# Rescheduling the key and value transposes of the window groups within each block of steps

A Trainium2 kernel in Tile, reviewed for correctness before it was run.

## The reference

~~~python
import numpy as np
import jax
import jax.numpy as jnp
def _softmax(x, axis=-1):
    return jax.nn.softmax(x, axis=axis)
def _gelu(x):
    return jax.nn.gelu(x, approximate=True)
def _silu(x):
    return jax.nn.silu(x)
def _sigmoid(x):
    return jax.nn.sigmoid(x)
def _layernorm(x, axis=-1, eps=1e-05):
    m = jnp.mean(x, axis=axis, keepdims=True)
    v = jnp.var(x, axis=axis, keepdims=True)
    return (x - m) / jnp.sqrt(v + eps)
def _scatter_add(tgt, idx, src, axis=0):
    return tgt.at[idx].add(src)
def _segment_sum(src, seg, n):
    return jax.ops.segment_sum(src, seg, n)
kernel_name = 'mk_gnn_preln_d1_gnn_r8_1a4c0d'
def setup_inputs(seed: int=0):
    np.random.seed(seed)
    _w = jnp.asarray
    def _rec_inputs():
        import jax
        import jax.numpy as jnp
        _gk = jax.random.key(seed)
        x = -0.0005121 + 1.001 * jax.random.normal(jax.random.fold_in(_gk, 1), (6250, 64), jnp.float32)
        _s = jax.random.randint(jax.random.fold_in(_gk, 2), (100000,), 0, 6250, jnp.int32)
        _d = jax.random.randint(jax.random.fold_in(_gk, 3), (100000,), 0, 6250, jnp.int32)
        _loop = jnp.arange(6250, dtype=jnp.int32)
        src = jnp.concatenate([_s, _d, _loop])
        dst = jnp.concatenate([_d, _s, _loop])
        _o = jnp.argsort(dst, stable=True)
        src = src[_o]
        dst = dst[_o]
        edge_attr_64 = -8.16379e-05 + 0.999858 * jax.random.normal(jax.random.fold_in(_gk, 12), (206250, 64), jnp.float32)
        return (x, src, dst, edge_attr_64)
    x, src, dst, edge_attr_64 = _rec_inputs()
    def _L0_gnn_setup():
        import jax, jax.numpy as jnp
        import numpy as np
        N_NODES = 6250
        N_EDGES = 200000
        HID = 64
        key = jax.random.key(seed)
        ks = jax.random.split(key, 8)
        node_feat = jax.random.normal(ks[0], (N_NODES, HID), dtype=jnp.float32)
        edge_feat = jax.random.normal(ks[1], (N_EDGES, HID), dtype=jnp.float32)
        src = jax.random.randint(ks[2], (N_EDGES,), 0, N_NODES, dtype=jnp.int32)
        dst = jax.random.randint(ks[3], (N_EDGES,), 0, N_NODES, dtype=jnp.int32)
        s1 = 1.0 / np.sqrt(HID)
        s2 = 1.0 / np.sqrt(2 * HID)
        W1 = jax.random.uniform(ks[4], (HID, 2 * HID), jnp.float32, -s1, s1)
        b1 = jax.random.uniform(ks[5], (2 * HID,), jnp.float32, -s1, s1)
        W2 = jax.random.uniform(ks[6], (2 * HID, HID), jnp.float32, -s2, s2)
        b2 = jax.random.uniform(ks[7], (HID,), jnp.float32, -s2, s2)
        return {'node_feat': node_feat, 'edge_feat': edge_feat, 'src': src, 'dst': dst, 'W1': W1, 'b1': b1, 'W2': W2, 'b2': b2}
    _L0_gnn_all = _L0_gnn_setup()
    _L0_gnn_in = {k: v for k, v in _L0_gnn_all.items() if k in ('W1', 'b1', 'W2', 'b2')}
    del _L0_gnn_all
    return {'x': x, 'src': src, 'dst': dst, 'edge_attr_64': edge_attr_64, 'L0_gnn_W1': _L0_gnn_in['W1'], 'L0_gnn_b1': _L0_gnn_in['b1'], 'L0_gnn_W2': _L0_gnn_in['W2'], 'L0_gnn_b2': _L0_gnn_in['b2']}
def reference(x, src, dst, edge_attr_64, L0_gnn_W1, L0_gnn_b1, L0_gnn_W2, L0_gnn_b2):
    import jax
    import jax.numpy as jnp
    def _L0_gnn_ref(node_feat, edge_feat, src, dst, W1, b1, W2, b2):
        import jax, jax.numpy as jnp
        import numpy as np
        N_NODES = 6250
        N_EDGES = 200000
        HID = 64
        msg = node_feat[src] + edge_feat
        agg = jax.ops.segment_sum(msg, dst, num_segments=node_feat.shape[0])
        h = jax.nn.relu(agg @ W1 + b1)
        return h @ W2 + b2
    h = jnp.maximum(_layernorm(x, axis=-1), 0.0)
    x = x + _L0_gnn_ref(h, edge_attr_64, src, dst, L0_gnn_W1, L0_gnn_b1, L0_gnn_W2, L0_gnn_b2)
    return x
_drawn_inputs = setup_inputs
def setup_inputs(seed=0):
    import zlib
    import numpy as np
    out = dict(_drawn_inputs(seed))
    spreads = {}
    factors = {'L0_gnn_b1': 7.07, 'L0_gnn_b2': 3.761}
    for name, (base, spread) in spreads.items():
        noise = np.random.default_rng([zlib.crc32(name.encode()), seed]).standard_normal(out[name].shape)
        drawn = base * np.exp(spread * noise) if base else spread * noise
        out[name] = jnp.asarray(drawn.astype(out[name].dtype))
    for name, factor in factors.items():
        out[name] = (out[name] * factor).astype(out[name].dtype)
    return out
~~~

## The kernel before

This version passed the check below.

Parts that the change does not touch are left out, as marked.

~~~python
from contextlib import ExitStack
import concourse.bass as bass
import concourse.tile as tile
from concourse import mybir
from concourse.bass import ds
from concourse.masks import make_identity
from concourse._compat import with_exitstack
F32 = mybir.dt.float32
BF16 = mybir.dt.bfloat16
I32 = mybir.dt.int32
I16 = mybir.dt.int16
U8 = mybir.dt.uint8
F8 = mybir.dt.float8e5
F32R = mybir.dt.float32r
AF = mybir.ActivationFunctionType
OP = mybir.AluOpType
AX = mybir.AxisListType
PSUM = bass.MemoryType.PSUM
P = 128
N = 6250
E = 206250
D = 64
HID = 128
EPS = 1e-5
NP = 126
J = 8
G = -(-E // (P * J))
GN = 256
GB = 2
W = 42
CN = 42
JQ = 4
JP = 3
CT = JQ * JP
CE = CT * P
CQ = JP * P
QS = (0, 9, 20, 24)
WQ = 18
QP = 32
assert WQ <= QP and JQ * QP == 128 and QS[-1] + WQ == CN
WR = 64
WR_BITS = 6
ACOLS = N + W + WR
GP = 18
GA = G - GP
EA = GA * P * J
JL = 4
assert (E - (G - 1) * P * J) <= P * JL and J % JL == 0
HI = 49
LO_BITS = 7
DST_BITS = 13
V = 3
SLOTS = 127
NX = 14
BT = 84
BN = V * BT
NW = 23
SB = 3
ST = 6
STEPS = BT // ST
FRESH = 10
SC = ST * V
TURNS = (1, 8, 12)
TURN = ((0, "k"), (1, "0"), (2, "1"), (2, "v"), (3, "p"))
SPLITS = (7, 8, 9)
CLEARS = (61, 47, 33, 19, 14)
SECOND = (6, 7, 8, 9, 10, 11, 15)
PART = (0, 0, 10, 10, 20, 20, 30, 30, 40, 40, HI)
CHUNKS = ((7, 7), (11, 11), (13, 13))
FIRST_CHUNKS = ((7, 7), (10, 10), (13, 13))
LAST_CHUNKS = ((3, 3), (7, 7), (10, 10))
TAKE = 0
PLACE = 3
GROUPS = (1, 3)
LAST_GROUPS = (1, 5, 9, 12)
LAYERS = {11: 2, 5: 1}
EARLY = 7
EARLY_PARTS = {9: (0, 8), 10: (8, 20), 11: (20, 28), 12: (28, 41), 13: (41, HI)}
BY_VECTOR = 24
LAST = 0
MORE = V * LAST
assert NW % 2 or not MORE
PAIR = 2 * ST
WPC = 64
TILES = NW * BT + LAST
NWIN = TILES - NX
NS = NWIN * V
IC = -(-NWIN // P)
PC = -(-IC // 2)
FAR = 16383
NC = NS // CN
CV = CN // V
assert NC * CN == NS and BN % CN == 0 and CV * V == CN and NX == CV
RC = P // JQ
NT = -(-NC // RC)
L1 = 256
NR = GN * P * J // L1 // P
Q1 = 64
QA = Q1 + P
assert Q1 % 32 == 0 and Q1 + 96 <= GA < QA
DUMP = N + 2
A8 = 8
WS = 4
WL = 2
WE = 4
MARK = 0x4300
DIGIT_BITS = 0x4200
ONE = 0x3c
TOP = 0x60
HOTS = 2
EB = 36
HT = 18
R = 7 * EB
assert EB % HT == 0 and HT % ST == 0 and 32 * WS == P and 32 * WL >= HI and STEPS % 2 == 0 and FRESH % 2 == 0
HEAD_US = 1.7
STEP_US = 1.04
GATHER_US = 2.0
WORDS_US = 1.7
LAND_US = 4.0
NEED_P = N - 31 * GP - 6
OPENING_US = 8.0
@with_exitstack
def gnn_kernel(ctx: ExitStack, tc: tile.TileContext, x, src_t, dst_t, dst_g, edge, w1, b1, w2, b2, out):
    nc = tc.nc
    start = [b * BN - (NX * V if b > SB else 0) for b in range(NW + 1)] + [NS] * (MORE > 0)
    while start[-1] < N:
        start.append(min(start[-1] + BN, N))
    NB = len(start) - 1
    pairs = [(start[b + 1] - start[b]) // 2 for b in range(NB)]
    assert max(pairs) == NP and 2 * sum(pairs) == N and start[NW] + MORE == NS
    def nodes(b):
        return start[b + 1] - start[b] + (MORE if b == NW - 1 else 0)
    def columns_of_block(b):
        return BN + (MORE if b == NW - 1 else 0)
    def block_of(n):
        b = min(n // STEPS, NW - 1)
        return b, n - b * STEPS
    consts = ctx.enter_context(tc.tile_pool(name="consts", bufs=1))
    dram = ctx.enter_context(tc.tile_pool(name="dram", bufs=1, space=bass.MemoryType.DRAM))
    ps = ctx.enter_context(tc.tile_pool(name="ps", bufs=2, space=PSUM))
    work = ctx.enter_context(tc.tile_pool(name="work", bufs=2))
    small = ctx.enter_context(tc.tile_pool(name="small", bufs=1))
    table = dram.tile([HI * P, D], F32, name="table")
    packed = dram.tile([QA * P * J, 1], I32, name="packed")
    packed_1 = dram.tile([(Q1 + 1) * P * J, 1], I32, name="packed_1")
    agg = consts.tile([P, ACOLS], F32, name="sums")
    h2 = consts.tile([P, HI, 2 * D], F32R, name="h2")
    kq = consts.tile([P, 2, R, 2, 2], BF16, name="kq")
    kv = consts.tile([P, R, 2, 2], BF16, name="kv")
    hotb = consts.tile([P, HOTS, HT, (WS + WL) * A8], I32, name="hotb")
    late = ctx.enter_context(tc.tile_pool(name="late", bufs=1))
    pools = [tc.tile_pool(name=n, bufs=1, reuse_waits="tile") for n in ("lists", "other")]
    pr = pools[0].__enter__()
    order = tc.manual_schedule()
    order.__enter__()
    firsts_i = small.tile([P, NR], I32, name="firsts_i")
    nc.sync.dma_start(firsts_i.unsqueeze(2), dst_g.rearrange("q h (r k) -> q (h r) k", k=L1)[:, :, 0:1])
    src = pr.tile([P, GA * J], I32, name="src")
    dstn = pr.tile([P, 2, P * J], I32, name="dstn")
    dst_rows = dst_g.rearrange("q h k -> (q h) k")
    nc.scalar.dma_start(src[:, :Q1 * J], src_t[:, :Q1 * J])
    nc.sync.dma_start(dstn[:Q1 + 1, 0], dst_rows[:Q1 + 1])
    firstp_i = small.tile([1, GP + GA % 2], I32, name="firstp_i")
    nc.scalar.dma_start(firstp_i.rearrange("o (q h k) -> o q h k", h=2, k=1),
                        dst_g[GA // 2:G // 2, :, 0:1].unsqueeze(0))
    xl = consts.tile([P, HI, D], F32, tag="x", name="xl")
    nc.gpsimd.memset(xl[:, HI - 1, :], 0.0)
    thirds = [(0, 16), (16, 32), (32, HI)]
    def load_x(k, queue):
        h0, h1 = thirds[k]
        h1 = min(h1, HI - 1)
        queue.dma_start(xl[:, h0:h1, :], x[h0 * P:h1 * P, :].rearrange("(h l) d -> l h d", l=P))
    nc.sync.dma_start(xl[:N % P, HI - 1, :], x[N - N % P:, :])
    load_x(0, nc.sync)
    load_x(1, nc.sync)
    zero = small.tile([P, 1], F32, name="zero")
    nc.vector.memset(zero, 0.0)
    starts = small.tile([1, NT * RC], F32, name="starts")
    nc.vector.memset(starts, 0.0)
    ones = consts.tile([P, P], F32, name="ones")
    nc.vector.memset(ones, 1.0)
    onesb = small.tile([P, P], BF16, name="onesb")
    nc.vector.memset(onesb, 1.0)
    minus = small.tile([P, P], BF16, name="minus")
    nc.vector.memset(minus, -1.0)
    fixed = hotb[96:].bitcast(U8)
    nc.gpsimd.memset(fixed[:, :, :, :P], ONE)
    nc.gpsimd.memset(fixed[:, :, :, P:], TOP)
    root = small.tile([P, 1], F32, name="root")
    nc.scalar.activation(root, zero, AF.Sqrt)
    HW = V * P
    iota_hw = small.tile([P, IC + 1], F32, name="iota_hw")
    nc.gpsimd.iota(iota_hw, pattern=[[HW, IC + 1]], base=0, channel_multiplier=0,
                   allow_small_or_imprecise_dtypes=True)
    iota_v = pr.tile([P, P], F32, name="iota_v")
    nc.gpsimd.iota(iota_v, pattern=[[V, P]], base=-HW, channel_multiplier=0,
                   allow_small_or_imprecise_dtypes=True)
    nfirst = small.tile([P, IC], F32, name="nfirst")
    nc.gpsimd.iota(nfirst, pattern=[[HW, IC]], base=0, channel_multiplier=V,
                   allow_small_or_imprecise_dtypes=True)
    shift = consts.tile([P, 2 * P], F32, name="shift")
# ... lines 202 to 204 left out
    iota = consts.tile([P, WR], F32, name="iota")
    nc.gpsimd.iota(iota, pattern=[[1, WR]], base=0, channel_multiplier=0,
                   allow_small_or_imprecise_dtypes=True)
    iota_a = consts.tile([P, A8], BF16, name="iota_a")
    nc.gpsimd.iota(iota_a, pattern=[[4, A8]], base=P, channel_multiplier=0,
                   allow_small_or_imprecise_dtypes=True)
    iota_w = consts.tile([P, WE], BF16, name="iota_w")
    nc.gpsimd.iota(iota_w, pattern=[[1, WE]], base=P, channel_multiplier=0,
                   allow_small_or_imprecise_dtypes=True)
    edge_w = small.tile([P, 4], F32, name="edge_w")
    for k, of in enumerate((1.0 - W, 0.5, WQ - 0.5)):
        nc.gpsimd.memset(edge_w[:, k:k + 1], of)
    needed = small.tile([1, GP], F32, name="needed")
    nc.gpsimd.iota(needed, pattern=[[31, GP]], base=NEED_P, channel_multiplier=0,
                   allow_small_or_imprecise_dtypes=True)
    begins_i = pr.tile([P, NC], I32, name="begins_i")
    nc.gpsimd.iota(begins_i, pattern=[[CV, NC]], base=P, channel_multiplier=-1)
    row_e = small.tile([1, JQ], F32, name="row_e")
    nc.gpsimd.iota(row_e, pattern=[[CQ, JQ]], base=0, channel_multiplier=0, allow_small_or_imprecise_dtypes=True)
    row_n = small.tile([1, RC, JQ], F32, name="row_n")
# ... lines 225 to 227 left out
    iota_q = small.tile([P, CQ], I16, name="iota_q")
    nc.gpsimd.iota(iota_q, pattern=[[CN, CQ]], base=CN - 1, channel_multiplier=0)
    select = consts.tile([P, W], F32, name="select")
# ... lines 231 to 237 left out
    below = small.tile([P, P], BF16, name="below")
    nc.gpsimd.affine_select(below, onesb, pattern=[[1, P]], compare_op=OP.is_gt, fill=0.0,
                            base=0, channel_multiplier=-1)
    srcl = pr.tile([P, 2, P, J], I32, name="srcl")
# ... lines 242 to 246 left out
    inside = small.tile([P, PC + 1], F32, name="inside")
    nc.vector.memset(inside, 0.0)
    bank = ps.tile([P, 512], F32, name="bank", bufs=1)
    nc.vector.memset(bank, 0.0)
    begins = small.tile([P, NC], F32, name="begins")
    nc.vector.tensor_scalar(begins_i, begins_i, P - 1, None, op0=OP.bitwise_and)
    nc.vector.tensor_scalar(begins, begins_i, 0, None, op0=OP.is_equal)
    identb = consts.tile([P, P], BF16, name="identb")
    nc.vector.tensor_copy(identb, ident)
    firsts = small.tile([P, NR], F32, name="firsts")
    nc.vector.tensor_copy(firsts, firsts_i)
    from_hw = pr.tile([P, NR, IC + 1], BF16, name="from_hw")
    nc.vector.tensor_tensor(from_hw, firsts.unsqueeze(2).to_broadcast([P, NR, IC + 1]),
                            iota_hw.unsqueeze(1).to_broadcast([P, NR, IC + 1]), op=OP.is_ge)
    n_hw = small.tile([P, NR], F32, name="n_hw")
    nc.vector.tensor_reduce(n_hw, from_hw, AX.X, OP.add)
    rest = small.tile([P, NR], F32, name="rest")
    nc.vector.scalar_tensor_tensor(rest, n_hw, -float(HW), firsts, op0=OP.mult, op1=OP.add)
    in_hw = pr.tile([P, NR, IC], BF16, name="in_hw")
    nc.vector.tensor_tensor(in_hw, from_hw[:, :, :IC], from_hw[:, :, 1:], op=OP.subtract)
    less = pr.tile([P, NR, P], BF16, tag="less", name="less")
    nc.vector.tensor_tensor(less, rest.unsqueeze(2).to_broadcast([P, NR, P]),
                            iota_v.unsqueeze(1).to_broadcast([P, NR, P]), op=OP.is_lt)
    pf = ps.tile([P, IC], F32, tag="po", name="pf", bufs=1)
# ... lines 271 to 273 left out
    row = small.tile([P, IC], F32, name="row")
    nc.vector.tensor_scalar(row, pf, float(P * NR - 1), 0.0, op0=OP.add, op1=OP.max)
    row_i = small.tile([P, IC], I32, name="row_i")
    nc.vector.tensor_copy(row_i, row)
    middle = small.tile([P, IC], F32, name="middle")
    nc.vector.tensor_scalar(middle, row, float(L1), float(L1 // 2), op0=OP.mult, op1=OP.add)
    nhalf = small.tile([P, IC], F32, name="nhalf")
    nc.vector.tensor_scalar(nhalf, nfirst, -1.0, 0.5, op0=OP.mult, op1=OP.add)
    def gather(rows, source, index, op=OP.bypass):
        nc.gpsimd.indirect_dma_start(out=rows, out_offset=None, in_=source,
                                     in_offset=bass.IndirectOffsetOnAxis(ap=index, axis=0), compute_op=op)
    limit = small.tile([P, IC], F32, name="limit")
    nc.gpsimd.memset(limit[:, :4], float(Q1 * P * J))
    nc.gpsimd.memset(limit[:, 4:], float(EA))
    first = small.tile([P, IC, 2], F32, name="first")
    first_i = small.tile([P, IC], I32, name="first_i")
    rows_of = {}
    def fetch_row(i):
        at = rows_at + i * L1 if i < 11 else squares_at + (i - 11) * L1
        rows_of[i] = agg[:, at:at + L1].bitcast(I32)
        gather(rows_of[i], dst_g.rearrange("q h (r k) -> (q h r) k", k=L1), row_i[:, i:i + 1])
# ... lines 295 to 303 left out
    rel = consts.tile([P, NT * RC, JQ, JP], BF16, name="rel")
    dst_p = consts.tile([P, GP, J], I32, name="dst_p")
    rel_p = dst_p.bitcast(F32)
    base_i = consts.tile([1, GP], I32, name="base_i")
    row2 = small.tile([P, GP], F32, name="row2")
    starts_i = small.tile([1, NC], I32, name="starts_i")
    cols = small.tile([P, NT + 1], F32, name="cols")
    cols_i = small.tile([P, NT], I32, name="cols_i")
    known = {}
    def chunk_starts(c0, c1, tag="po", bufs=1):
        px = ps.tile([P, GN], F32, tag=tag, name="pstart", bufs=bufs)
        for i in range(IC):
            a, z = max(-(-i * P // CV), c0), min(-(-(i + 1) * P // CV), c1)
            if a < z:
                nc.tensor.matmul(px[:1, a - c0:z - c0], first[:, i, 0:1], begins[:, a:z], start=True, stop=True)
        known["s", c0] = px
    def chunk_rows(c0, c1):
        px = known.pop(("s", c0))
        s = starts[:, c0:c1]
        nc.vector.tensor_scalar(s, px[:1, :c1 - c0], float(G * P * J - CE), None, op0=OP.min)
        nc.vector.tensor_copy(starts_i[:, c0:c1], s)
    def chunk_quarters(t0, t1):
        n = (t1 - t0) * RC
        assert n <= JP * RC
        quarters = late.tile([P, JP * RC, JQ], F32, tag="dstq", bufs=2, name="quarters")[0:1, :n]
# ... lines 329 to 331 left out
    def chunk_columns(t0, t1, tag="po", bufs=1):
        px = ps.tile([P, NT + 1], F32, tag=tag, name="pcols", bufs=bufs)
# ... lines 334 to 348 left out
    def fetch_dst(t):
        dsts[t] = late.tile([P, CQ], I32, tag="dstq", bufs=2, name="dstq")
# ... lines 351 to 357 left out
    def chunk_turn(t):
        relq = known.pop(("n", t)).rearrange("r (p k) -> r k p", k=JP)
        pt = ps.tile([P, JP, P], F32, tag="po", name="pdst", bufs=1)
# ... lines 361 to 367 left out
    for b in range(NW):
        c0 = start[b] // CN
        c1 = c0 + nodes(b) // CN
        units += [(b, c, min(c1 - c, GB), i) for i, c in enumerate(range(c0, c1, GB))]
    assert sum(unit[2] for unit in units) == NC
    of_block = [[u for u, unit in enumerate(units) if unit[0] == b] for b in range(NW)]
    first_edges = {}
    def load_chunk(u, k):
# ... lines 376 to 383 left out
        if k < n:
            feats[u][k] = work.tile([P, CT, D], F32, name="feat", bufs=4)
# ... lines 386 to 392 left out
    def chunk_hot(u):
        _, c, n, _ = units[u]
        hot_of[u] = work.tile([P, GB, CT, WQ], F32, tag="hotf", name="hotf")
# ... lines 396 to 399 left out
    def chunk_sum(u, c):
        _, _, n, i = units[u]
        at = (i * GB + c) * D
        for k in range(JP):
            for q in range(JQ):
                j = q * JP + k
                nc.tensor.matmul(bank[q * QP:q * QP + WQ, at:at + D], hot_of[u][:, c, j, :], feats[u][c][:, j, :],
                                 start=(k == 0), stop=(k == JP - 1))
        for k in range(c, c + 1 if c < n - 1 else GB):
            load_chunk(u + 2, k)
    def take_sums(b):
# ... lines 411 to 431 left out
    def tiles_of(g):
        return J if g < G - 1 else JL
    to_add = []
    done_at = [0] * G
# ... lines 436 to 514 left out
    def src_turn(k):
        a, z = parts[k]
        nc.scalar.activation(srcf[:, a * J:z * J], src[:, a * J:z * J], AF.Copy)
        pts[k] = ps.tile([P, J, P], F32, tag="pc", name="psrc")
# ... lines 519 to 539 left out
    firstp = small.tile([1, GP], F32, name="firstp")
    nc.vector.tensor_copy(firstp, firstp_i[:, GA % 2:])
    pe = ps.tile([P, GP], F32, tag="po", name="pe", bufs=1)
# ... lines 543 to 554 left out
    w1s = consts.tile([P, HID], F32, name="w1s")
    nc.sync.dma_start(w1s[:D, :], w1)
    nc.sync.dma_start(w1s[D:, :], w1)
    w2s = consts.tile([HID, D], F32, name="w2s")
    nc.sync.dma_start(w2s, w2)
    b1s = consts.tile([HID, 1], F32, name="b1s")
    nc.sync.dma_start(b1s, b1.rearrange("(p o) -> p o", o=1))
    b2s = consts.tile([NP, D], F32, name="b2s")
    nc.sync.dma_start(b2s, b2.partition_broadcast(NP))
    src_p = consts.tile([P, GP * J], I32, name="src_p")
# ... lines 565 to 570 left out
    src_copy(1)
    def table_rows(index, tmp):
        nc.vector.tensor_scalar(tmp, index, LO_BITS, None, op0=OP.logical_shift_right)
        nc.vector.tensor_scalar(index, index, P - 1, None, op0=OP.bitwise_and)
        nc.vector.scalar_tensor_tensor(index, index, float(HI), tmp, op0=OP.mult, op1=OP.add)
    def find_groups():
        nc.vector.tensor_scalar(base_i, row2[0:1, :], 0.0, float(N - 1), op0=OP.max, op1=OP.min)
        nc.vector.tensor_tensor(rel_p, dst_p, row2.unsqueeze(2).to_broadcast([P, GP, J]), op=OP.subtract)
    words_of = {}
    def fetch_words(i0, n, p, index):
        words_of[i0] = late.tile([P, 2, P], I32, name="words", bufs=2)
        for i in range(n):
            gather(words_of[i0][:p, i, :], packed_1[:, :] if i0 < 4 else packed[:, :], index[i])
    def fetch_pair(i0):
        n = min(2, IC - i0)
        fetch_words(i0, n, P, [first_i[:, i:i + 1] for i in range(i0, i0 + n)])
    unpacked = {}
    def unpack(i0, n, p, base, checked):
        words = words_of.pop(i0)[:p, :n]
        code = late.tile([P, 3, 2, 2, P], I16, name="code")
        both = code[:p, 0, :, :n]
        low = words.bitcast(I16).rearrange("p i (s o) -> p i s o", o=2)[..., 0]
        node = late.tile([P, 2, P], I32, name="node")[:p, :n]
        near = late.tile([P, 2, P], I16, name="near")[:p, :n]
        other = late.tile([P, 2, P], I16, name="other")[:p, :n]
# ... lines 596 to 621 left out
    def turn_keys(i, p):
        code = unpacked[i]
        pk = ps.tile([P, 512], F32, tag="pv", name="pk").rearrange("s (q i k) -> s q i k", q=2, k=2)
# ... lines 625 to 628 left out
    def turn_values(i, p):
        code = unpacked.pop(i)
        pw = ps.tile([P, 512], F32, tag="po", name="pw", bufs=1)[:, :2 * P].rearrange("s (i k) -> s i k", k=2)
# ... lines 632 to 640 left out
    def key_copies(i, q, cols):
        pk = turned["k", i] if q == 0 else turned.pop(("k", i))
        for a, n, at in in_ring(cols):
            nc.scalar.activation(
# ... lines 645 to 660 left out
    def unpack_pair(i0):
        n = min(2, IC - i0)
        return unpack(i0, n, P, nfirst[:, i0:i0 + n], min(P, NWIN - i0 * P) if n == 1 else P)
    SX = (SB + 1) * BT - NX
    def columns(i):
# ... lines 666 to 668 left out
    second_n = consts.tile([1, NX], I32, name="second_n")
    second_b = small.tile([NX, 1], F32, name="second_b")
    flags = {}
    def second_ends():
        ends = small.tile([P, IC + 1], F32, name="ends")
        nc.vector.memset(ends[:, IC:], float(EA))
        nc.vector.tensor_scalar(ends[:, :IC], first[:, :, 0], float(EA), None, op0=OP.min)
        pn = ps.tile([P, IC], F32, tag="po", name="pnext", bufs=1)
# ... lines 677 to 679 left out
    def second_flags():
        ends, pn = flags["ends"], flags.pop("next")
        flag = small.tile([P, IC], BF16, name="flag")
        nc.vector.scalar_tensor_tensor(flag, pn, -float(SLOTS), ends[:, :IC], op0=OP.add, op1=OP.is_gt)
        flags["flag"] = flag
    def second_ranks():
        flag = flags["flag"]
        prk = ps.tile([P, IC], F32, tag="po", name="prk", bufs=1)
# ... lines 688 to 692 left out
    def second_picks():
        flag, ends, prk = flags["flag"], flags["ends"], flags.pop("rank")
        fl = small.tile([P, 4, IC], F32, name="fl")
# ... lines 696 to 701 left out
        pick = late.tile([P, IC, NX], F32, tag="part", name="pick")
# ... lines 703 to 705 left out
    def second_words():
        pick, of, one = flags["pick"], flags["of"], flags["one"]
        pxn = ps.tile([P, 2 + NX], F32, tag="po", name="pxn", bufs=1)
# ... lines 709 to 714 left out
    def second_found():
        px, pn = flags.pop("found")
        second_i = small.tile([NX, 1], I32, name="second_i")
# ... lines 718 to 723 left out
    RP = 4
    bad = small.tile([P, 2 + 2 * RP], F32, name="bad")
    sums_of = small.tile([P, 3], F32, name="sums_of")
    found = small.tile([1, 5], F32, name="found")
    def outside(k):
        over = ps.tile([P, 512], F32, tag="po", name="over", bufs=1)[:, :GP * J]
        nc.scalar.activation(over, rel_p.rearrange("p g j -> p (g j)"), AF.Relu, scale=1.0 if k else -1.0,
                             bias=edge_w[:, 0:1] if k else 0.0, accum_out=bad[:, k:k + 1])
    def inside_rel(n):
        part, k = divmod(n, 2)
        m = NC * CT // RP
        a = rel[:, :NC].rearrange("p c q k -> p (c q k)")[:, part * m:(part + 1) * m]
        over = ps.tile([P, 512], F32, tag="po", name="over", bufs=1)[:, :m]
        nc.scalar.activation(over, a, AF.Sign, scale=-1.0 if k else 1.0, bias=edge_w[:, 1 + k:2 + k],
                             accum_out=bad[:, 2 + n:3 + n])
    def limits():
# ... lines 740 to 744 left out
        pb = ps.tile([P, 3], F32, tag="po", name="pb", bufs=1)
        nc.tensor.matmul(pb, ones, sums_of, start=True, stop=True)
        known["b"] = pb
    odd_i = small.tile([1, 1], I32, name="odd_i")
# ... lines 749 to 756 left out
    NSTEP = -(-TILES // ST)
    codes = {}
    hots = {}
    AHEAD = 2
    def encode(k):
        c, n = k * EB % R, min(EB, TILES - k * EB)
        at = work.tile([P, EB, 2, A8], BF16, name="at", bufs=1)
        of = work.tile([P, EB, 2, WE], BF16, name="of", bufs=1)
        for to, iota_k, m, key in ((at, iota_a, A8, kq[:, 0]), (of, iota_w, WE, kq[:, 1])):
            nc.vector.tensor_tensor(
                to[:, :n].rearrange("s i k (m o) -> s (i k) m o", o=2),
                iota_k.rearrange("s (m o) -> s m o", o=2).unsqueeze(1).to_broadcast([P, 2 * n, m // 2, 2]),
                key[:, c:c + n].rearrange("s i k o -> s (i k) o").unsqueeze(2).to_broadcast([P, 2 * n, m // 2, 2]),
                op=OP.is_equal)
        pairs_of = of[:, :n].rearrange("s i k (m o) -> s (i k) m o", o=2)
# ... lines 772 to 786 left out
    def count(n):
        t0 = (n - 1) * ST
        pc = ps.tile([P, 1024], F32, tag="pc", name="pc")
# ... lines 790 to 795 left out
        of = pc[:, :PAIR * WPC].bitcast(U8).rearrange("p (m h k) -> p h m k", h=WPC, k=4)[:, :HI, :, :V]
        own = HI - (BY_VECTOR if n == NSTEP - 1 else 0)
        nc.scalar.activation(to[:, :own], of[:, :own], AF.Copy)
        if own < HI:
            nc.vector.tensor_copy(to[:, own:], of[:, own:])
    def products(b, a, z, part=None):
        if b not in pvs:
            pvs[b] = ps.tile([P, 512], F32, tag="pv", name="pv")[:, :columns_of_block(b)]
        c0 = ring_from(b)
        runs = [(c0, columns_of_block(b))] if part is None else [(c, v - u) for u, v, c in ring_runs(b, *part)]
        for h in range(a, z):
            for c, n in runs:
                nc.tensor.matmul(pvs[b][:, c - c0:c - c0 + n], h2[:, h, :], ring[:, h, c:c + n],
                                 start=(h == 0 and c == runs[0][0] and not (part and part[0])),
                                 stop=(h == HI - 1 and not (part and part[1] < columns_of_block(b))))
    after = consts.tile([P, HI * D], F32, tag="x", name="after")
    XB = 4
# ... lines 813 to 829 left out
    SECONDS = [(SB + 1) * STEPS + FRESH + 1 + 4 * k for k in range(-(-NX // 2))]
    def add_products(b):
        pv = pvs.pop(b)
        n = nodes(b)
        for a, z, c in at_columns(b, 0, n):
            to = agg[:, start[b] + a:start[b] + z]
            if b <= SB:
                nc.vector.tensor_copy(to, pv[:, c:c + z - a])
            else:
                nc.vector.tensor_tensor(to, to, pv[:, c:c + z - a], op=OP.add)
        if b == SB:
            for a, z, c in at_columns(b, n, n + NX * V):
                nc.vector.tensor_copy(tail[:, a - n:z - n], pv[:, c:c + z - a])
    def add_seconds(k):
        n = min(2, NX - k)
        node = nc.values_load_multi_w_load_instructions(
            second_n[0:1, k:k + n], engines=[mybir.EngineType.DVE], min_val=0, max_val=DUMP,
            skip_runtime_bounds_check_because="sums of a node's number and 0, at most DUMP by a min")[1]
        for j in range(n):
            to = agg[:, ds(node[j], V)]
            nc.vector.tensor_tensor(to, to, tail[:, (k + j) * V:(k + j + 1) * V], op=OP.add)
    def residual(g):
# ... lines 852 to 854 left out
        while b < b1:
            z = b + 1
            while z < b1 and pairs[z] == pairs[b]:
                z += 1
            to = xs[slot][:, b - b0:z - b0]
# ... lines 860 to 872 left out
    def mlp_hidden(b, k=0):
        n = start[b + 1] - start[b]
        made[b >= NW] = start[b + 1]
        ph = ps.tile([P, BN], F32, tag="pc" if k else "po", name="ph", bufs=2 if k else 1)
        nc.tensor.matmul(ph[:, :n], w1s, agg[:, start[b]:start[b + 1]], start=True, stop=True)
        outs[b] = hids[k]
        nc.scalar.activation(outs[b][:, :n], ph[:, :n], AF.Relu, bias=b1s)
    def mlp_product(b, k=0):
        hid = outs[b]
        po = ps.tile([P, 2, D], F32, tag="pc" if k else "po", name="po", bufs=2 if k else 1)
        for k in range(2):
            nc.tensor.matmul(po[:pairs[b], k, :], hid[:, k:2 * pairs[b]:2], w2s, start=True, stop=True)
        outs[b] = po
    def mlp_add(b):
        assert b in biased
        y = xs_of[b][:pairs[b]]
        nc.vector.tensor_tensor(y, outs.pop(b)[:pairs[b]], y, op=OP.add)
    def mlp_store(b):
        stored.add(b)
        nc.sync.dma_start(out[start[b]:start[b + 1], :].rearrange("(p k) d -> p k d", k=2), xs_of[b][:pairs[b]])
    parts_of = {}
    def load_h(g):
        parts_of[g] = work.tile([P, J, D], F32, name="pfeat", bufs=4)
        n = tiles_of(g)
        rows = edge[g * P * J:g * P * J + P * n, :].rearrange("(p e j) d -> e p (j d)", e=J // n, j=n)
        for e in range(J // n):
            nc.sync.dma_start(parts_of[g][e * P * n // J:(e + 1) * P * n // J, :n].rearrange("p j d -> p (j d)"),
                              rows[e])
    queue = []
    pool = [0.0]
    def fetch_h(g):
        if g not in parts_of:
            load_h(g)
        for j in range(tiles_of(g)):
            queue.append((GATHER_US, lambda j=j: gather(
                parts_of[g][:, j, :], table[:, :], src_p[:, (g - GA) * J + j:(g - GA) * J + j + 1], OP.add)))
        queue.append((0.0, lambda: fetched.setdefault(g, pool[0])))
    fetched = {}
    def pool_until(us):
        while queue and pool[0] <= us:
            cost, f = queue.pop(0)
            pool[0] += cost
            f()
    def features_h(g):
        read_bases(g, 1)
        sum_group(g, parts_of.pop(g))
        if g + 4 < G:
            fetch_h(g + 4)
    fetch_pair(0)
    for g in range(GA, GA + 2):
        load_h(g)
    for i in range(7, IC):
        fetch_row(i)
    norm_scale()
    for f in unpack_pair(0):
        f()
    turn(0, P, columns(0))
    place(2, 5)
    fetch_pair(2)
    norm_h(0)
    src_merge(1)
    everything = packed.rearrange("(q k) o -> q (k o)", k=P * J)
    nc.sync.dma_start(everything[Q1:], dstn[:, 1])
    nc.sync.dma_start(everything[:Q1], dstn[:Q1, 0])
    chunk_starts(0, 2 * RC, "pc", 2)
    src_hi = late.tile([P, GP * J], I32, tag="part", name="src_hi")
    table_rows(src_p, src_hi)
    norm_h(1)
    chunk_rows(0, 2 * RC)
    chunk_quarters(0, 2)
    chunk_columns(0, 2, "pc", 2)
    norm_h(2)
    pools[0].__exit__(None, None, None)
    ring = ctx.enter_context(pools[1]).tile([P, HI, (STEPS + FRESH) * SC], F32R, name="ring")
    chunk_index(0, 2)
    fetch_dst(0)
    fetch_dst(1)
    encode(0)
    load(0)
    rows_of_tiles(0)
    seek(7, 8)
    for g in range(GA + 2, GA + 4):
        load_h(g)
    load(1)
    before = {
        2: [lambda: [fetch_h(g) for g in range(GA, GA + 4)]],
        3: [lambda: chunk_nodes(0)],
        4: [lambda: chunk_turn(0), lambda: place(7, 8)],
        12: [find_groups],
        87: [lambda: chunk_starts(2 * RC, NC)],
        89: [lambda: chunk_rows(2 * RC, NC)],
        90: [lambda: chunk_quarters(2, NT)],
        93: [lambda: chunk_columns(2, NT)],
        95: [lambda: chunk_index(2, NT)],
        100: [lambda: outside(0), lambda: outside(1)],
        (NW - 1) * STEPS + 8: [limits],
        (NW - 1) * STEPS + 9: [limits_found],
    }
    for k, n in enumerate(CLEARS):
        before.setdefault(n, []).append(lambda k=k: clear(k, len(CLEARS)))
    for n in range(2 * RP):
        before.setdefault(106 + 14 * n, []).append(lambda n=n: inside_rel(n))
    for k in range(3):
        before.setdefault(SPLITS[k], []).append(lambda k=k: split_upper(k))
        before.setdefault(SPLITS[k] + 1, []).append(lambda k=k: split_lower(k))
    for n, f in zip(SECOND, (second_ends, second_flags, second_ranks, second_picks, second_words, second_found, second_fetch)):
        before.setdefault(n, []).append(f)
    def deadline(c):
        return c // EB * EB // ST - EB // ST + AHEAD - 1
    turns = {}
    tops = {}
    def encoded(n):
        return ((n - AHEAD) * ST // EB + 2) * EB
    def unpack_later(n, f):
        fs = []
        before.setdefault(n, []).append(lambda: fs.extend(f()))
        for k in range(4):
            before.setdefault(n + k, []).append(lambda k=k: fs[k]())
    def turn_later(n, i, p, cols):
        for k, f in TURN:
            (turns if f in "kv" else tops).setdefault(n + k, []).append(
                {"k": lambda: turn_keys(i, p), "v": lambda: turn_values(i, p), "0": lambda: key_copies(i, 0, cols),
                 "1": lambda: key_copies(i, 1, cols), "p": lambda: value_powers(i, cols)}[f])
    for i in range(1, IC):
        c0, c1 = columns(i)[0][2], columns(i)[-1][2] + columns(i)[-1][1] - columns(i)[-1][0]
        n = min((n for n in range(deadline(c0) + 1 - TURN[-1][0]) if n % STEPS in TURNS and c1 - R <= encoded(n)),
                key=lambda n: (TURNS.index(n % STEPS), -n))
        if i > 1 and i % 2 == 0:
            before.setdefault(max(n - 20, 3), []).append(lambda i=i: i > 2 and queue.insert(
                0, (WORDS_US * 2, lambda: fetch_pair(i))))
            unpack_later(n - 4, lambda i=i: unpack_pair(i))
        assert n <= (NW - 1) * STEPS + 7
        turn_later(n, i, P, columns(i))
    n = 23
    assert n + TURN[-1][0] <= deadline(SX)
    unpack_later(n - 4, lambda: unpack(2 * PC, 1, NX, second_b, NX))
    turn_later(n, 2 * PC, NX, [(0, NX, SX)])
    for t in range(1, NT):
        n = 78 + 14 * t
        before.setdefault(n, []).append(lambda t=t: t > 1 and queue.insert(0, (GATHER_US, lambda: fetch_dst(t))))
        n = 33 if t == 1 else 87 + 14 * t
        before.setdefault(n, []).append(lambda t=t: chunk_nodes(t))
        before.setdefault(n + 2 + (t > 1), []).append(lambda t=t: chunk_turn(t))
    def clock(n):
        return n * HEAD_US if n < STEPS else STEPS * HEAD_US + (n - STEPS) * STEP_US
    for g in range(len(kept)):
        n = 40 + 4 * g if g < 2 else 94 if kept[g][2] == 2 else XB * g * STEPS + 10
        before.setdefault(n, []).append(lambda g=g: residual(g))
        before.setdefault(min(n + 12, NSTEP - 1), []).append(lambda g=g: add_b2(g))
    ready = []
    queued = set()
    later = {}
    def at_step(step, f, *a):
        later.setdefault(step, []).append(lambda: f(*a))
    def mlp(m, n, late):
        for k, f in zip((0, late, late + 1, late + 2), (mlp_hidden, mlp_product, mlp_add, mlp_store)):
            at_step(n + k, f, m)
    for b in range(NW):
        n = b * STEPS
        for u, at_c in zip(of_block[b], FIRST_CHUNKS if b == 0 else CHUNKS if b < NW - 1 else LAST_CHUNKS):
            at_step(n + at_c[0] - 2, chunk_hot, u)
            for c in range(units[u][2]):
                at_step(n + at_c[c], chunk_sum, u, c)
        if b < NW - 1:
            at_step(n + STEPS + TAKE, take_sums, b)
            for u in of_block[b]:
                at_step(n + STEPS + PLACE, chunk_place, u)
    h_next = GA
    def add_later(n):
        upto = h_next
        def f():
            add_sums()
            for m in range(NW + 1, NB):
                if (start[m + 1] + 30) * (E / N) <= upto * P * J and m not in queued:
                    queued.add(m)
                    ready.append(m)
        at_step(n, f)
    assert len(PART) == FRESH + 1
    for n in range(NSTEP):
        b, s = block_of(n)
        for f in tops.get(n, []) + before.get(n, []):
            f()
        if n % 2:
            count(n)
        if n % (HT // ST) == 0:
            rows_of_tiles(n // (HT // ST) + 1)
        if n % (EB // ST) == AHEAD and n // (EB // ST) * EB + EB < TILES:
            encode(n // (EB // ST) + 1)
        if b and 1 <= s < FRESH:
            products(b - 1, PART[s], PART[s + 1])
        if b == NW - 1 and s in EARLY_PARTS:
            products(b, *EARLY_PARTS[s], part=(0, EARLY * SC))
        if b and s == FRESH:
            add_products(b - 1)
            if b - 1 > SB:
                ready.append(b - 1)
        if n in SECONDS:
            k = SECONDS.index(n)
            add_seconds(2 * k)
            if 2 * k + 2 >= NX:
                ready[:0] = range(SB + 1)
        if s in LAYERS and ready:
            mlp(ready.pop(0), n, LAYERS[s])
        for f in later.pop(n, []) + turns.pop(n, []):
            f()
        if n >= 3:
            if s in (GROUPS if b < NW - 1 else LAST_GROUPS) and h_next < G and fetched.get(h_next, 1e9) + LAND_US <= clock(n + 2):
                group_hot(h_next)
                at_step(n + 2, features_h, h_next)
                h_next += 1
                add_later(n + 5)
            if n == 3:
                pool[0] = clock(n - 1) + OPENING_US
            pool_until(clock(n) + LAND_US)
    pool_until(2 * NSTEP * STEP_US)
    for n in sorted(later):
        for f in later[n]:
            f()
    add_sums()
    b = NW - 1
    take_sums(b)
    ends = [m for m in range(NW + 1, NB) if m not in queued and
            (start[m + 1] + 30) * (E / N) <= h_next * P * J] + ready
    queued.update(ends)
    pieces = [lambda: [chunk_place(u) for u in of_block[b]]]
    for m in ends:
        pieces += [lambda f=f, m=m: f(m) for f in (mlp_hidden, mlp_product)]
        pieces.append(lambda m=m: [mlp_add(m), mlp_store(m)])
    rest = range(h_next, G)
    for g in rest[:GB]:
        group_hot(g)
    def last_group(g):
        add_sums()
        if g >= h_next + GB:
            group_hot(g)
        features_h(g)
    pieces += [lambda g=g: last_group(g) for g in rest]
    for k, f in enumerate(pieces):
        products(b, HI * k // (len(pieces) + 1), HI * (k + 1) // (len(pieces) + 1), (EARLY * SC, columns_of_block(b)))
        f()
    products(b, HI * len(pieces) // (len(pieces) + 1), HI, (EARLY * SC, columns_of_block(b)))
    add_sums()
    h_next = G
    add_products(b)
    last = [b] + [m for m in range(NW, NB) if m not in queued]
    assert len(last) <= 3
    for k, m in enumerate(last):
        mlp_hidden(m, k)
    for k, m in enumerate(last):
        mlp_product(m, k)
    for m in last:
        mlp_add(m)
# ... lines 1125 to 1129 left out
    with tc.If(odd > 0):
# ... lines 1131 to 1133 left out
        top = small.tile([P, 2, 2], F32, name="top")
        dst4 = [work.tile([P, P * J // 2], I32, tag="feat", bufs=4, name="dst4") for _ in range(4)]
        for k in range(4):
            nc.sync.dma_start(dst4[k], dst_g[:, k // 2, k % 2 * (P * J // 2):(k % 2 + 1) * (P * J // 2)])
        wides = [work.tile([1, G], dt, tag="hotf", name="wides") for dt in (F32, I32)]
        for which in (OP.min, OP.max):
# ... lines 1140 to 1142 left out
            diag2 = work.tile([P, P, 2], F32, tag="pfeat", bufs=4, name="diag2")
            nc.vector.tensor_tensor(diag2, ident.unsqueeze(2).to_broadcast([P, P, 2]),
                                    top[:, :, 0].unsqueeze(1).to_broadcast([P, P, 2]), op=OP.mult)
            pe2 = ps.tile([P, GN], F32, tag="po", name="pe2", bufs=1)
# ... lines 1147 to 1153 left out
        with tc.For_i(0, G, 1) as g:
            feat = work.tile([P, J, D], F32, tag="pfeat", bufs=4, name="feat2")
            hsrc = work.tile([P, J, D], F32, tag="pfeat", bufs=4, name="hsrc")
# ... lines 1157 to 1159 left out
            index = work.tile([P, J], I32, name="index", bufs=1)
            nc.sync.dma_start(index, src_t[:, ds(g * J, J)])
            index_hi = work.tile([P, J], I32, name="index_hi", bufs=1)
            table_rows(index, index_hi)
            dst_1 = work.tile([P, J], I32, name="dst_1", bufs=1)
            nc.sync.dma_start(dst_1, dst_t[:, ds(g * J, J)])
            left = work.tile([P, J], F32, name="left", bufs=1)
            nc.vector.tensor_tensor(left, dst_1, firsts_of[:, ds(g, 1)].to_broadcast([P, J]), op=OP.subtract)
            for j in range(J):
                gather(hsrc[:, j, :], table[:, :], index[:, j:j + 1])
            first_n = nc.values_load(bases_of[0:1, ds(g, 1)], engines=[mybir.EngineType.DVE],
                                     min_val=0, max_val=N - 1)
            more = nc.values_load(wides[1][0:1, ds(g, 1)], min_val=0, max_val=N // WR + 1)
            with tc.For_i(0, more, 1) as w:
                hot = work.tile([P, J, WR], F32, tag="pfeat", bufs=4, name="hotr")
# ... lines 1175 to 1177 left out
                pr2 = ps.tile([D, WR], F32, tag="po", name="pr2", bufs=1)
# ... lines 1179 to 1190 left out
def kernel(x, src, dst, edge_attr_64, L0_gnn_W1, L0_gnn_b1, L0_gnn_W2, L0_gnn_b2):
# ... lines 1192 to 1215 left out
    args = [nc.dram_tensor(f"in_{k}", a.shape, mybir.dt.from_np(a.dtype), kind="ExternalInput").ap()
            for k, a in arrays.items()]
    args.append(nc.dram_tensor("out_y", (N, D), F32, kind="ExternalOutput").ap())
# ... lines 1219 to 1223 left out
~~~

## The change

The step loop transposes each group of 128 windows' unpacked keys and values into the `kq` and `kv` rings, spread over four consecutive steps. The change moves the start of this work, the key transposes, to the first step of a block, before that block's `products` begin on the TensorEngine. Step residues 2 and 12 remain as fallbacks, and group 1 is pinned to residue 2. The arithmetic is unchanged; only the order of issue moves, to even out the load on the engines.

~~~diff
--- before.py
+++ after.py
@@ -59,9 +59,9 @@
 ST = 6
 STEPS = BT // ST
 FRESH = 10
 SC = ST * V
-TURNS = (1, 8, 12)
+TURNS = (0, 2, 12)
 TURN = ((0, "k"), (1, "0"), (2, "1"), (2, "v"), (3, "p"))
 SPLITS = (7, 8, 9)
 CLEARS = (61, 47, 33, 19, 14)
 SECOND = (6, 7, 8, 9, 10, 11, 15)
@@ -994,10 +994,10 @@
                 {"k": lambda: turn_keys(i, p), "v": lambda: turn_values(i, p), "0": lambda: key_copies(i, 0, cols),
                  "1": lambda: key_copies(i, 1, cols), "p": lambda: value_powers(i, cols)}[f])
     for i in range(1, IC):
         c0, c1 = columns(i)[0][2], columns(i)[-1][2] + columns(i)[-1][1] - columns(i)[-1][0]
-        n = min((n for n in range(deadline(c0) + 1 - TURN[-1][0]) if n % STEPS in TURNS and c1 - R <= encoded(n)),
-                key=lambda n: (TURNS.index(n % STEPS), -n))
+        n = min((n for n in range(deadline(c0) + 1 - TURN[-1][0]) if n % STEPS in (TURNS if i > 1 else (2,)) and c1 - R <= encoded(n)),
+                key=lambda n: (i > 1 and TURNS.index(n % STEPS), -n))
         if i > 1 and i % 2 == 0:
             before.setdefault(max(n - 20, 3), []).append(lambda i=i: i > 2 and queue.insert(
                 0, (WORDS_US * 2, lambda: fetch_pair(i))))
             unpack_later(n - 4, lambda i=i: unpack_pair(i))
~~~

## The check

The check is the build for the chip, then a run in the instruction-level simulator with its race detector on. The run must end, and the outputs must be finite and agree with the reference within bounds. The ways it can end:

A. it passes
B. a data race: two accesses to the same memory (SBUF, PSUM or DRAM) that nothing orders, a PSUM bank conflict among them
C. a semaphore race: a wait that different increments can meet, or an increment or clear that is not ordered with a wait and can change what the wait sees
D. deadlock or hang: instructions wait on each other for ever, whether the build finds the cycle, the simulator stops, or the run times out
E. NaN or inf turns up in an output or on the way
F. wrong values: finite, but they differ from the reference by more than the check allows
G. a read of memory that was never written or still holds another tile's data, or an access out of bounds
H. the build refuses the kernel: no space, an operand or instruction that the hardware rules do not allow, or a check of the builder such as low-precision accumulation
I. the chip stops the program with an error

## The review, before the run

**Chosen steps.** `deadline(c)` is 6·(c//36) − 5, and `encoded(n)` is 36·((n−2)//6 + 2).
- Group 1 has c0 = 128 and c1 = 256, so n ≤ 10. Residue 2 leaves only n = 2, and the old choice was 1. The candidate set is not empty. `i > 1 and TURNS.index(...)` gives False for group 1, so no lookup fails.
- Groups 2 to 14 move from 29, 57, 71, 99, 113, 141, 155, 183, 197, 225, 239, 267, 281 to 28, 56, 70, 98, 112, 140, 154, 182, 196, 224, 238, 266, 280. Each moves exactly one step earlier, and the assert at 315 holds.

**`kq`/`kv` ring, R = 252.** A write must not replace columns that are still to be encoded.
- Group 2 needs n ≥ 20 and gets 28. Group 4 needs 62 and gets 70. Group 11 needs 212 and gets 224. Group 14 needs 272 and gets 280.
- Group 1 wraps onto columns 0..3, which `encode(0)` read before the loop.
- The upper limit also holds. Group 1 finishes at step 5, and its first column is encoded at step 14.

**PSUM tag "pv", two slots.** `pk` lives from `tops[n]` to `tops[n+2]`, now s = 0 to 2. The previous `pvs` tile is drained by `add_products` at s = 10, and the next is first written at s = 1. At most two are live. The second-window group (n = 23 to 25) shares with `pvs[0]`, which ends at step 24. The early tile of the last block starts at step 317, long after 282. Safe.

**PSUM tag "po", one slot.** `pw` now lives from the end of s = 2 to `tops` at s = 3.
- `mlp_product` at s = 13 is drained by `mlp_add` in `later` at s = 0, so it is free by then. The other layer uses s = 5 to 7.
- `chunk_starts` holds the slot over 87 to 89 and `chunk_columns` over 93 to 95. Group 5 uses 100 to 101, after `outside` in `before[100]`.
- Group 6 releases at `tops[115]`, ahead of `chunk_nodes` in `before[115]`. Group 7 does the same at 143.
- For group 1, `chunk_turn(0)` runs in `before[4]`, then `pw` in `turns[4]`, and `second_ends` only at 6.
- `chunk_place` sits at s = 3 in the middle of the product accumulation, and `add_products` copies over `agg` for b ≤ SB. It therefore most plausibly accumulates into `pvs`, with `take_sums` copying `bank` to SBUF. Neither should hold "po" across s = 2.

**Words.** Pair 4's fetch enters the queue at 50 and is unpacked at 66, the same 16-step lead as before. With two `words` slots, pair 2 (unpacked 24 to 27) and the second windows (19 to 22) are both done by 50. A one-step shift in the pool queue may move a group to another step, but `fetched` still guards it.

**Least trusted place: `code`, one slot in `late`.** The second windows are unpacked at 19 to 22. Their keys turn at 23, and their values are read by `turn_values` in `turns[25]`. Pair 2's unpack moves from 25..28 to 24..27.
- `before` runs ahead of `turns`. Previously only its first piece preceded that last read; now pieces 0 and 1 do.
- If piece 1 makes the first write of the new `code`, that write needs a slot whose last reader is issued later. In a manual schedule this could be a slot deadlock at build.
- The bodies of the pieces are left out. Declaration order suggests a chain `node`, `near`, `other`, then `both` and the digits, which puts the first `code` write in piece 2 (step 26) or later. If piece 0 wrote it, the passing version already lived with the overlap.
- Even if piece 1 writes `code`, the writer is probably VectorE and the reader TensorE. Under a per-engine order the TensorE transpose would not need any later VectorE work.
- All other pairs have wide gaps. Group 3's values are read at 58 and pair 4 is unpacked from 66.

**Numerics, dtypes, shapes.** No operand changes. Reordered additions into `agg` could differ only in rounding. Tile derives the semaphores from the accesses it sees, and the matmuls here all have their stationary operand at partition 0 (no separate row tiles), so moving these calls in trace order should leave no unordered pair in this kernel.

Chances: A 78%, B 2%, C 1%, D 12%, E 1%, F 2%, G 2%, H 2%, I 0%.

Forecast: A

## The result

The version passed the check.

## An earlier try

An earlier version of this change deadlocked:

~~~text
DeadlockException: Deadlock detected!
Tile code_1014 (needed by I-1018, InstTensorScalarPtr from kernel.py::598) is waiting for a slot of tag 'code' (without tag= or offset=, a tile's tag is its name) of pool 'late' (bufs=1); all of that tag's slots are held by code_902.
Tile feat_1095 (needed by I-1096, InstDMACopy from kernel.py::386) is waiting for a slot of tag 'feat' (without tag= or offset=, a tile's tag is its name) of pool 'work' (bufs=4); all of that tag's slots are held by feat_1004, feat_806, feat_820, feat_990.
If the tiles on a line above must be live at the same time, raise bufs= for their tag or give some of them another tag.
  line 1219, in kernel: with tile.TileContext(nc) as tc:
~~~

From that version to this one:

~~~diff
--- before.py
+++ after.py
@@ -54,19 +54,19 @@
 NX = 14
 BT = 84
 BN = V * BT
 NW = 23
 SB = 3
 ST = 6
 STEPS = BT // ST
 FRESH = 10
 SC = ST * V
-TURNS = (13, 8, 3)
+TURNS = (0, 2, 12)
 TURN = ((0, "k"), (1, "0"), (2, "1"), (2, "v"), (3, "p"))
 SPLITS = (7, 8, 9)
 CLEARS = (61, 47, 33, 19, 14)
 SECOND = (6, 7, 8, 9, 10, 11, 15)
 PART = (0, 0, 10, 10, 20, 20, 30, 30, 40, 40, HI)
 CHUNKS = ((7, 7), (11, 11), (13, 13))
 FIRST_CHUNKS = ((7, 7), (10, 10), (13, 13))
 LAST_CHUNKS = ((3, 3), (7, 7), (10, 10))
 TAKE = 0
~~~

## Which parts matter

Each of these was run through the same check:

- the change without its part at lines 63 to 63 (from `TURNS = (1, 8, 12)`) of the kernel before: passed the check
- the change without its part at lines 998 to 999 (from `n = min((n for n in range(deadline(c0) + 1 - TURN[-1][0]) if n % STEPS`) of the kernel before: passed the check

## Why

**Where the change lands.** Every group from 2 to 14 has a legal step of residue 0, so the fallbacks 2 and 12 are never used for them. Each moves one step earlier: group 2 from 29 to 28, group 4 from 71 to 70, and so on. Group 1 is pinned to step 2. The run without the new selection lines passed, and there group 1 falls to step 0. The run with the old `TURNS` passed with group 1 at 2. So neither part carries the result alone.

**The narrow place: `code`, one slot in `late`.** The second windows are unpacked from step 19 by `unpack_later(n - 4, ...)` with n = 23. Their last read is `turn_values` in `turns[25]`. Pair 2 is unpacked from n − 4, where n is group 2's step: 25 in the old version, 24 now.

**The earlier try decides what matters.** With `TURNS = (13, 8, 3)` group 2 takes step 27, so pair 2's unpack starts at step 23. In every other case the gap between the last read of one `code` and the next unpack is several steps. The holder code_902 is therefore the second windows' tile, and the waiter code_1014 is pair 2's.

- In code order, code_902 is first written at step 19. The write I-1018 into code_1014 comes at step 23, and the holder's last read comes after both, at step 25.
- Numbers run in one sequence (`feat_1095`, then I-1096). After `code` come `node`, `near` and `other`, so I-1018 is the first instruction after the four `tile()` calls. The first write of `code` is thus at the start of the unpack, in its first step.
- A write ahead of the last read in code order is not fatal by itself. The old version does this within step 25 and the new one by a step, and both pass.

**What closes the cycle at step 23.** The second line of the message shows that feat_1095 cannot get a slot. The block 1 units are 3, 4 and 5. Unit 3 is summed at step 21 and loads unit 5; unit 4 is summed at step 25 and loads unit 6. So feat_1095 is unit 6's load, and the slots still hold units 4 and 5. Unit 4's `chunk_sum` has not finished.

In step 25 that sum is issued before the last `code` read, by `later.pop(n, []) + turns.pop(n, [])`. It needs `hot_of[4]`, which `chunk_hot` builds in `later[23]`, behind the `before` list where I-1018 sits. If both run on one engine, the ring is complete: I-1018 waits for the step 25 transposes, these stand behind the sum on TensorE, the sum needs the hot tile, and the hot tile stands behind I-1018.

**Why the new version escapes.** Unpacking from step 24 puts the first write after `chunk_hot` in step 23. Among the work shown, nothing TensorE needs up to `turns[25]` is issued later on the waiting engine. `rows_of_tiles` at step 24 serves step 27, and `add_products(0)` frees a "pv" tile not needed by then. The write only waits a while. The margin is one step.

**Other places.** The ring limits hold: `c1 - R <= encoded(n)` and `deadline(c0)` bound each step, and group 2 needs at least 20 and at most 34. In the steps counted, "pv" never holds more than its two tiles and "po" never more than its one, as far as the printed lines show, and the build found no deadlock.

**Not settled.** The engines of line 598 and of `chunk_hot` stand in omitted lines, so that link is inferred. Step 23 with some other repair was not run.

## On a chip

The simulator pass does not show that the new steps save time on a chip: the code places gathers by fixed estimates such as `GATHER_US` and `LAND_US`, and no timing is shown. This rests on the code; no chip run is shown.

## The review in hindsight

The forecast was right, and the review named the right place: the single `code` slot between the second windows and pair 2. It also counted the steps correctly, 24 to 27 against `turns[25]`.

Its main reason was wrong. It said: "Declaration order suggests a chain `node`, `near`, `other`, then `both` and the digits, which puts the first `code` write in piece 2 (step 26) or later." The numbers in the earlier try's message put that write right after the `tile()` calls, so it does precede the holder's last read. That message was not available to the review, and the unpack body is left out.

The fallback argument was the one that fits the evidence: "Under a per-engine order the TensorE transpose would not need any later VectorE work." It was stated without a trace. What had to be checked is visible: `later` runs before `turns`, so unit 4's `chunk_sum` at step 25 precedes the read, and its `chunk_hot` sits at step 23. One step earlier the same sentence would most likely have been false. The remark "the passing version already lived with the overlap" covers step 25, not the move to 24. A slip without effect: `turn_keys` runs in `turns[n]`, not in `tops[n]`, which only shortens the life of `pk`.

## What to carry to other kernels

When a change moves the first write of a one-slot tile ahead of the holder's last read in a manual schedule, list what the reading engine must finish before that read. Then see whether any of that work depends, directly or through another engine, on an instruction issued after the new write on the engine that would wait. Here a start at step 24 passed and a start at step 23 deadlocked. In a slot deadlock message, the other blocked tiles and the numbering help show which work is stuck.
